# A change to a kernel

A Trainium2 kernel in raw Bass. Each change is traced through the code before it is run; then its result is given, and at the end why.

## The inputs

From the reference program:

~~~python
kernel_name = 'mk_xattn_ffn_d1_seqx_r8_02cea0'
~~~

The reference program's inputs, by name, type and shape:

~~~text
x: float32 [32, 56, 128]
ctx_1024: float32 [32, 1500, 128]
L0_xattn_Wq: float32 [128, 128]
L0_xattn_bq: float32 [128]
L0_xattn_Wk: float32 [128, 128]
L0_xattn_bk: float32 [128]
L0_xattn_Wv: float32 [128, 128]
L0_xattn_bv: float32 [128]
L0_ffn_Wq: float32 [16, 64, 128]
L0_ffn_Wk: float32 [16, 64, 128]
L0_ffn_Wv: float32 [8, 64, 128]
L0_ffn_Ws: float32 [16, 8, 128]
L0_ffn_Wd: float32 [16, 8, 128]
L0_ffn_Wo: float32 [8, 128, 64]
~~~

## The kernel

This version passes the check below. Parts that the changes do not touch are left out, as marked.

~~~python
from contextlib import ExitStack
import concourse.bass as bass
from concourse import mybir
F32 = mybir.dt.float32
F16 = mybir.dt.float16
BF16 = mybir.dt.bfloat16
ALU = mybir.AluOpType
ACT = mybir.ActivationFunctionType
AX = mybir.AxisListType
P = 128
BANK = 512
def xattn_ffn(
    nc: bass.Bass,
    x: bass.AP,
    ctx: bass.AP,
    wq: bass.AP,
    bq: bass.AP,
    wk: bass.AP,
    bk: bass.AP,
    wv: bass.AP,
    bv: bass.AP,
    fwq: bass.AP,
    fwk: bass.AP,
    fwv: bass.AP,
    fws: bass.AP,
    fwd: bass.AP,
    fwo: bass.AP,
    out: bass.AP,
):
    B, S, C = x.shape
    L = ctx.shape[1]
    H, DH, _ = fwq.shape
    E = fwv.shape[0]
    assert C == P and S == 56 and H == 16 and DH == 64 and E == 8
    NP = B // 2
    DEEP = 3
    RING = 2 * DEEP
    SLOT = 64
# ... lines 39 to 45 left out
    HG = H // 4
# ... lines 47 to 52 left out
    with es:
        def sb(name, shape, dt=F32):
            return es.enter_context(nc.sbuf_tensor(name, shape, dt))
        def sem(name):
            return es.enter_context(nc.semaphore(name))
        ps = es.enter_context(nc.psum_tensor("ps", [P, 8, BANK], F32))
        ident = sb("ident", [P, P])
# ... lines 60 to 63 left out
        diag_h = sb("diag_h", [P, HALF, H], F16)
        diag_e = sb("diag_e", [P, HALF, E // 2], F16)
        rank = sb("rank", [P, 32, E], F16)
        x_all = sb("x_all", [P, NP * C])
        y_all = sb("y_all", [P, NP * C])
        bv_all = sb("bv_all", [P, C])
        bq_col = sb("bq_col", [P, 1])
        bk_col = sb("bk_col", [P, 1])
# ... lines 72 to 74 left out
        wq_nat = sb("wq_nat", [P, C])
        wk_nat = sb("wk_nat", [P, C])
        wv_nat = sb("wv_nat", [P, C])
# ... lines 78 to 88 stand in the diff
        nat = [sb(f"nat{k}", [P, 2, TK * C], F16) for k in range(RING)]
        ctxT = [sb(f"ctxT{b}", [P, 2 * TK * P], F16) for b in range(2)]
        qk_cur = [sb(f"qk_cur{s}", [P, 2, 2 * S], F16) for s in range(DEEP)]
        tmax = sb("tmax", [P, 2, SLOT])
# ... lines 93 to 96 left out
        p16 = sb("p16", [P, 2, TK, 2, SLOT], F16)
        rden = sb("rden", [P, 1])
        aoT = sb("aoT", [P, 2, SLOT])
# ... lines 100 to 104 left out
        fwq_nat = sb("fwq_nat", [P, H // 2, C])
        fwk_nat = sb("fwk_nat", [P, H // 2, C])
        fwv_nat = sb("fwv_nat", [P, E // 2, C])
        fws_nat = sb("fws_nat", [P, C])
        fwd_nat = sb("fwd_nat", [P, C])
        fwo_nat = sb("fwo_nat", [P, E // 2, 2, DH])
        mT = sb("mT", [P, 2, H, C], F16)
        wg = sb("wg", [P, 4, 2, HG, E])
        fwvT = sb("fwvT", [P, E, DH])
        wo2 = sb("wo2", [P, E // 2, C])
# ... lines 115 to 121 stand in the diff
        m1 = sb("m1", [P, 32])
        eq1 = sb("eq1", [P, 32, E], F16)
        r1 = sb("r1", [P, 32, E], F16)
        s1 = sb("s1", [P, 32], F16)
        oh1 = sb("oh1", [P, 32, E], F16)
        g2 = sb("g2", [P, 32, E])
        m2 = sb("m2", [P, 32])
        eq2 = sb("eq2", [P, 32, E], F16)
        r2 = sb("r2", [P, 32, E], F16)
        s2 = sb("s2", [P, 32], F16)
        oh2 = sb("oh2", [P, 32, E], F16)
        chosen = sb("chosen", [P, 2 * NQ * HG, E], F16)
        mix = sb("mix", [P, NQ, HG, E])
        mixp = sb("mixp", [P, 2, NQ * 2, H], F16)
        n_dv, n_dm, n_pj = NQ * 2 * HALF * H, NQ * HG * HALF * E // 2, NQ * 2 * DH
        assert n_dv + n_dm + n_pj <= RING * TK * C
        dv = ctxf_all[:, 0:n_dv].bitcast(F16).rearrange("p (s k t h) -> p s k t h", s=2, k=NQ * 2, h=H)
        dm = ctxf_all[:, n_dv:n_dv + n_dm].bitcast(F16).rearrange("p (k r t j) -> p k r t j", k=NQ * HG, r=2, j=E // 2)
        pj = ctxf_all[:, n_dv + n_dm:n_dv + n_dm + n_pj].bitcast(F16).rearrange("p (s k d) -> p s k d", s=2, d=DH)
        smn = sb("smn", [P, 2 * K16])
        e_sb = sb("e_sb", [P, K16, 2, SLOT])
        rs = sb("rs", [P, K16 * 2])
        rinv = sb("rinv", [P, K16 * 2])
        eT = sb("eT", [P, K16, P])
# ... lines 146 to 157 stand in the diff
        d_out = sem("d_out")
        c_zero = sem("c_zero")
        c_id = sem("c_id")
# ... lines 161 to 163 left out
        ln_var = sem("ln_var")
        ln_rstd = sem("ln_rstd")
        ln_x = sem("ln_x")
# ... lines 167 to 174 stand in the diff
        fp_dve = sem("fp_dve")
        f_xh = sem("f_xh")
        f_xl = sem("f_xl")
        ln_sqrt = sem("ln_sqrt")
        w_pe = sem("w_pe")
# ... lines 180 to 182 left out
        qk_pe = sem("qk_pe")
        qk_hi = sem("qk_hi")
        qk_lo = sem("qk_lo")
        cq_d = sem("cq_d")
# ... lines 187 to 196 left out
        mred = sem("mred")
# ... lines 198 to 254 left out
        f_o = sem("f_o")
        f_y = sem("f_y")
        t_ = [sem(f"top_step{n}") for n in range(10)]
        def after(eng, s, value):
            if not isinstance(value, int) or value > 0:
                eng.wait_ge(s, value)
# ... lines 261 to 267 stand in the diff
            return not isinstance(pair, int) or 0 <= pair < NP
        def slot(s, off, b):
            return 2 * ((s + off) % DEEP) + b
        def turned(pair, b, c):
            first = isinstance(pair, int) and pair == 0
            return 6 * pair + (TURNS_0 if first else TURNS)[b][c]
        GW = B * S // NG
        block = es.enter_context(nc.Block())
        @block.sync
        def _(sp):
            for dst, src in ((wq_nat[:, :], wq), (wk_nat[:, :], wk), (bq_col[:, :], bq.rearrange("(d o) -> d o", o=1)),
                             (bk_col[:, :], bk.rearrange("(d o) -> d o", o=1)), (wv_nat[:, :], wv)):
                sp.dma_start(dst, src).then_inc(d_w, 16)
            sp.wait_ge(x_zero, 2)
            for h in range(2):
                for b in range(2):
                    sp.dma_start(x_all[SLOT * b:SLOT * b + S, 2 * GC * h:2 * GC * (h + 1)].rearrange("t (p c) -> t p c", c=C),
                                 x_v[b][:, NP // 2 * h:NP // 2 * (h + 1), :]).then_inc(d_x[h], 16)
            def load(k, n):
                sp.dma_start(ctxf[k][:, 0:RPP * C], ctx[n, 0:RPP * P, :].rearrange("(p r) c -> p (r c)", r=RPP)).then_inc(d_ctx[k], 16)
# ... lines 288 to 296 stand in the diff
                after(sp, natlo, n - RING + 1)
                after(sp, natlo2, n - RING + 1)
                flat = ctx.rearrange("n l c -> (n l) c")
                sp.dma_start(ctxf[k][:, 0:RPP * C],
                             flat[bass.ds(n * L, RPP * P), :].rearrange("(p r) c -> p (r c)", r=RPP)).then_inc(d_ctx[k], 16)
                sp.dma_start(ctxf[k][0:REST, RPP * C:], flat[bass.ds(n * L + RPP * P, REST), :]).then_inc(d_ctx[k], 16)
                sp.dma_start(ctxf[k][REST:P, RPP * C:], flat[bass.ds(n * L + L - DUP, DUP), :]).then_inc(d_ctx[k], 16)
            with sp.Fori(1, 2) as i:
                for k in range(RING):
                    next_load(k, RING * i + k)
            for dst, src in (
# ... lines 308 to 312 left out
                (fwo_nat[:, :, 0, :], fwo[0:E // 2].rearrange("e f d -> f e d")),
                (fwo_nat[:, :, 1, :], fwo[E // 2:E].rearrange("e f d -> f e d")),
            ):
                sp.dma_start(dst, src).then_inc(d_fw, 16)
            with sp.Fori(2, B // RING) as i:
                for k in range(RING):
                    next_load(k, RING * i + k)
            for n in range(RING * (B // RING), B):
                next_load(n % RING, n)
            with sp.Fori(0, NP) as i:
                after(sp, f_y, i + 1)
                for b in range(2):
                    sp.dma_start(out.rearrange("n t c -> (n t) c")[bass.ds(i * (2 * S) + b * S, S), :],
                                 y_all[SLOT * b:SLOT * b + S, bass.ds(i * C, C)]).then_inc(d_out, 16)
            sp.wait_ge(d_out, 32 * NP)
        @block.gpsimd
        def _(pool):
            pool.memset(x_all[:, 0:2 * GC], 0.0).then_inc(x_zero, 1)
            pool.memset(ident[:, :], 0.0).then_inc(c_id, 1)
            pool.wait_ge(c_id, 1)
            pool.affine_select(out=ident[:, :], in_=ident[:, :], compare_op=ALU.not_equal, fill=1.0, base=0,
# ... lines 334 to 341 left out
            for b in range(2):
                pool.memset(rows_of[SLOT * b:SLOT * b + SLOT, b, :], -1.0).then_inc(c_zero, 1)
            pool.wait_ge(c_zero, 9)
            for e in range(E):
                pool.memset(rank[:, :, e], float(E - e)).then_inc(c_zero, 1)
# ... lines 347 to 357 left out
            def keep(pair):
                after(pool, x2d, pair + 1)
                pool.tensor_copy(x_all[:, bass.ds(pair * C, C)], x2_cur[:, :]).then_inc(x2c, 1)
            def keep_moments(pair):
                after(pool, mvc, pair + 1)
                pool.tensor_copy(mv_all[:, bass.ds(pair * 2, 2)], mv_cur[:, :]).then_inc(mvd, 1)
            def queries(pair, s):
                if isinstance(pair, int):
                    pool.wait_ge(qk_lo, min(NG, pair // 4 + 1 if pair < 4 else NG))
# ... lines 367 to 378 stand in the diff
                k = slice(GC * g, GC * (g + 1))
                pool.tensor_tensor(x_all[:, k].rearrange("p (n c) -> p n c", c=C), x_all[:, k].rearrange("p (n c) -> p n c", c=C),
                                   bv_all[:, :].unsqueeze(1).broadcast_to((P, 4, C)), ALU.add).then_inc(c_xbv, 1)
            def step(u, s):
                if has(u - 1):
                    low_probs(2 * u - 2, 0, u - 1)
                if has(u - 3):
                    keep_moments(u - 3)
                if has(u - 1):
                    low_probs(2 * u - 1, 1, u - 1)
                if has(u + 1):
# ... lines 390 to 413 stand in the diff
            for u in range(DEEP * (NP // DEEP - 1), NP + 3):
                step(u, u % DEEP)
        @block.scalar
        def _(act):
            act.wait_ge(c_id, 2)
            act.copy(ident16[:, :], ident[:, :]).then_inc(c_cast, 1)
            for b in range(2):
                act.copy(diag_q[SLOT * b:SLOT * b + SLOT, :], ident[SLOT * b:SLOT * b + SLOT, SLOT * b:SLOT * b + S]).then_inc(c_cast, 1)
            for q in range(4):
                r = slice(32 * q, 32 * q + 32)
                cut = ident[r, 32 * q:32 * q + HALF].unsqueeze(2)
                act.copy(diag_h[r, :, :], cut.broadcast_to((32, HALF, H))).then_inc(c_cast, 1)
                act.copy(diag_e[r, :, :], cut.broadcast_to((32, HALF, E // 2))).then_inc(c_cast, 1)
            act.wait_ge(w_pe, 1)
            act.copy(wqk[:, :], ps[:, 0, 0:C]).then_inc(w_act, 1)
            act.copy(qk_bias[:, :], ps[:, 0, C:C + 1]).then_inc(w_act, 1)
            act.wait_ge(w_pe, 2)
            act.copy(wvT[:, :], ps[:, 1, 0:C]).then_inc(w_act, 1)
            def deviations(g):
# ... lines 433 to 438 stand in the diff
            def qk_evac(g):
                act.wait_ge(w_act, 2)
# ... lines 441 to 446 stand in the diff
                act.copy(nat[k][:, 0, :], ctxf[k][:, :]).then_inc(nathi, 1)
            def t_evac(n, pair, b):
                after(act, tfull, turned(pair, b, 1))
                after(act, st_done, n - 1)
                act.copy(ctxT[b][:, 8 * P:16 * P], ps[:, (3 * b + 1) % 2, :].bitcast(F16)).then_inc(tev_a, 1)
            def exps(b, pair):
# ... lines 453 to 455 left out
                               ps[:, 2 + 2 * b:4 + 2 * b, 0:6 * S], ACT.Exp).then_inc(expd, 1)
                after(act, dend, pair)
# ... lines 458 to 485 stand in the diff
            deviations(1)
            split_hi(0, 0, 0)
            x_evac(0)
            deviations(2)
            split_hi(1, 1, 0)
            qk_evac(0)
            t_evac(0, 0, 0)
            split_hi(2, 2, 0)
            t_evac(1, 0, 1)
# ... lines 495 to 497 left out
            for u in range(DEEP):
                step(u, u, 0)
            with act.Fori(1, NP // DEEP - 1) as i:
                for s in range(DEEP):
                    step(DEEP * i + s, s, i)
            for u in range(DEEP * (NP // DEEP - 1), NP):
                step(u, u % DEEP, u // DEEP)
            act.wait_ge(fp_pe, 1)
            act.mul(fwvT[:, :, :], ps[:, 0, :].rearrange("p (e d) -> p e d", e=E), PJ_UP).then_inc(fp_act, 1)
            act.wait_ge(fp_pe, 2)
            for g in range(2):
                last = act.copy(wg[:, :, g, :, :].rearrange("p a b e -> p b a e"),
# ... lines 510 to 512 left out
            act.copy(wo2[:, :, :], ps[:, 2, :].rearrange("p (j f) -> p j f", f=C)).then_inc(fp_act, 1)
            mT_v = mT[:, 0, :, :].rearrange("p (a k h) c -> p h a k c", a=2, h=2)
            for h2 in range(2):
                act.wait_ge(fp_pe, 4 + h2)
                for a in range(2):
                    last = act.copy(mT_v[:, h2, a, :, :], ps[:, 4 * h2 + a, :].rearrange("p (k c) -> p k c", c=C))
# ... lines 519 to 521 left out
            def xnT_evac(i):
                after(act, f_xnT, i + 1)
                after(act, f_s, i)
                act.copy(xnT[:, 0:2 * S].rearrange("p (b t) -> p b t", b=2),
                         ps[:, 5, 0:P].rearrange("p (b t) -> p b t", b=2)[:, :, 0:S]).then_inc(f_xnTe, 1)
                act.copy(xn16[:, 0, :].rearrange("p (b t) -> p b t", b=2),
                         ps[:, 5, 0:P].rearrange("p (b t) -> p b t", b=2)[:, :, 0:S]).then_inc(f_xh, 1)
            def gates_out(i):
                after(act, f_g, i + 1)
                after(act, f_top, i)
                act.copy(g_sb[:, :, :].rearrange("p (g q n) e -> p q g (n e)", g=2, q=NQ),
# ... lines 533 to 537 left out
            def exps(i, b):
# ... lines 539 to 542 left out
                for k in range(K16):
                    last = act.activation(e_sb[:, k, b, 0:S], ps[:, b, S * k:S * k + S], ACT.Exp,
# ... lines 545 to 551 stand in the diff
                    act.mul(vT[:, :, :, 0:S], ps[:, 6:8, 0:8 * S].rearrange("p b (t h) -> p h b t", h=8),
                            1.0 / (MIX_UP * PJ_UP)).then_inc(f_vte, 1)
                if front:
# ... lines 555 to 557 left out
                    act.copy(pj[:, 0, :, :], ps[:, 3, :].rearrange("p (q d) -> p q d", d=DH)).then_inc(f_pje, 1)
                if back:
                    after(act, f_et, i)
                    after(act, f_pv, i - 1)
                    act.copy(eT[:, :, :].rearrange("p (a k) n -> p a (k n)", a=2), ps[:, 0:2, :]).then_inc(f_ete, 1)
                if front:
                    after(act, f_tr, i + 1)
                    after(act, f_d, i)
                    act.copy(mixp[:, 0, :, :], ps[:, 2, 0:P].rearrange("p (q h) -> p q h", h=H)).then_inc(f_tre, 1)
                if back:
                    after(act, f_vv, i)
                    after(act, f_pv, i - 1)
                    act.copy(v_sb[:, :, :].rearrange("p (a h) d -> p a (h d)", a=2), ps[:, 4:6, :]).then_inc(f_vve, 1)
                if front:
# ... lines 572 to 576 left out
                if nxt:
                    xnT_evac(i + 1)
                if back:
                    after(act, f_a, i - 1)
                    for b in range(2):
                        k = slice(K16 * b, K16 * b + K16)
                        after(act, f_nrm, 2 * i - 1 + b)
                        act.copy(ah[:, k, 0, :], attnf[:, k, :]).then_inc(f_ahi, 1)
                if nxt:
                    gates_out(i + 1)
                if front:
# ... lines 588 to 593 stand in the diff
                    act.copy(aT[:, :, :, 0:S],
                             ps[:, 4, 0:8 * S].rearrange("p (b t j) -> p j b t", b=2, j=E // 2)).then_inc(f_ae, 1)
                if front:
                    exps(i, 1)
            act.wait_ge(c_zero, 21)
# ... lines 599 to 618 stand in the diff
                    last = dve.bn_stats(bst_all[:, n, :], x_all[:, C * n:C * n + C])
                last.then_inc(ln_bn, 1)
                dve.wait_ge(ln_bn, g + 1)
                for n in range(4 * g, 4 * g + 4):
                    last = dve.bn_aggr(mv_all[:, 2 * n:2 * n + 2], bst_all[:, n, :])
                last.then_inc(ln_mv, 1)
                dve.wait_ge(ln_mv, g + 1)
                dve.tensor_scalar(st_ve[:, 4 * g:4 * g + 4], mv_all[:, :].rearrange("p (n k) -> p n k", k=2)[:, 4 * g:4 * g + 4, 1],
                                  EPS, None, ALU.add).then_inc(ln_var, 1)
            def ln_scale(g):
                dve.wait_ge(ln_sqrt, g + 1)
                dve.reciprocal(st_rstd[:, 4 * g:4 * g + 4], st_std[:, 4 * g:4 * g + 4]).then_inc(ln_rstd, 1)
            def ln_apply(g):
                dve.wait_ge(ln_rstd, g + 1)
                for n in range(4 * g, 4 * g + 4):
                    last = dve.tensor_scalar(y_all[:, C * n:C * n + C], x_all[:, C * n:C * n + C], mv_all[:, 2 * n:2 * n + 1],
                                             st_rstd[:, n:n + 1], ALU.subtract, ALU.mult)
                last.then_inc(ln_x, 1)
            def qk_low(g):
# ... lines 638 to 648 stand in the diff
                                  ALU.subtract).then_inc(natlo, 1)
            def t_evac(n, pair, b, c):
                after(dve, tfull, turned(pair, b, c))
                after(dve, st_done, n - 1)
                dve.tensor_copy(ctxT[b][:, 8 * P * c:8 * P * (c + 1)], ps[:, (3 * b + c) % 2, :].bitcast(F16)).then_inc(tev_d, 1)
            def tile_max(n, pair, b):
                after(dve, st_done, n + 1)
                after(dve, tmT, pair)
                dve.tensor_reduce(tmax[:, b, 0:S], ps[:, 2 + 2 * b:4 + 2 * b, 0:6 * S].rearrange("p a (t q) -> p q a t", t=6),
                                  AX.XY, ALU.max).then_inc(tmx, 1)
# ... lines 659 to 664 stand in the diff
                dve.wait_ge(nsh, pair + 1)
                after(dve, shd, 2 * pair)
                dve.tensor_scalar(dg[:, 0, :], diag_q[:, :], nshift[:, 0:1], None, ALU.mult).then_inc(dghi, 1)
                dve.wait_ge(dghi, pair + 1)
                dve.scalar_tensor_tensor(dg[:, 1, :], diag_q[:, :], nshift[:, 0:1], dg[:, 0, :],
                                         op0=ALU.mult, op1=ALU.subtract).then_inc(dgr, 1)
# ... lines 671 to 677 left out
            def result(pair):
                after(dve, rdn, pair + 1)
                after(dve, x2c, pair)
                dve.wait_ge(c_xbv, 1 if isinstance(pair, int) and pair < 4 else NG)
                after(dve, prj, pair + 1)
                dve.scalar_tensor_tensor(x2_cur[:, :], ps[:, 6, 2 * P:3 * P], rden[:, 0:1],
                                         x_all[:, bass.ds(pair * C, C)], op0=ALU.mult, op1=ALU.add).then_inc(x2d, 1)
# ... lines 685 to 688 left out
                dve.wait_ge(bsd, pair + 1)
                after(dve, mvd, pair)
# ... lines 691 to 718 stand in the diff
                    t_evac(2 * u + 3, u + 1, 1, 0)
                if has(u - 2):
                    moments(u - 2)
                if has(u - 1):
                    sums_out(u - 1)
                    den_out(u - 1)
                if has(u + 2):
# ... lines 726 to 733 stand in the diff
            ln_scale(0)
            ln_apply(0)
            ln_stats(2)
            ln_scale(1)
# ... lines 738 to 763 stand in the diff
                    step(DEEP * i + s, s)
            for u in range(DEEP * (NP // DEEP - 1), NP + 2):
                step(u, u % DEEP)
# ... lines 767 to 774 left out
            dve.tensor_scalar(st_ve[:, :], mv_all[:, :].rearrange("p (n k) -> p n k", k=2)[:, :, 1], EPS, None, ALU.add).then_inc(l2a, 1)
# ... lines 776 to 778 left out
            def normalise(i):
                after(dve, f_xnT, i)
                dve.tensor_scalar(xn[:, :], x_all[:, bass.ds(i * C, C)], mv_all[:, bass.ds(i * 2, 1)],
                                  st_rstd[:, bass.ds(i, 1)], ALU.subtract, ALU.mult).then_inc(f_xn, 1)
            per8 = lambda t: t[:, :].unsqueeze(2).broadcast_to((P, 32, E))
            def top_two(i):
                after(dve, f_ge, i + 1)
                dve.tensor_reduce(m1[:, :], g_sb[:, :, :], AX.X, ALU.max).then_inc(t_[0], 1)
# ... lines 787 to 789 left out
                dve.tensor_tensor(r1[:, :, :], eq1[:, :, :], rank[:, :, :], ALU.mult).then_inc(t_[2], 1)
                dve.wait_ge(t_[2], i + 1)
                dve.tensor_reduce(s1[:, :], r1[:, :, :], AX.X, ALU.max).then_inc(t_[3], 1)
# ... lines 793 to 795 left out
                dve.scalar_tensor_tensor(g2[:, :, :], oh1[:, :, :], -3.0e38, g_sb[:, :, :], op0=ALU.mult, op1=ALU.add).then_inc(f_top, 1)
            def second(i):
                dve.wait_ge(f_top, i + 1)
                dve.tensor_reduce(m2[:, :], g2[:, :, :], AX.X, ALU.max).then_inc(t_[5], 1)
# ... lines 800 to 802 left out
                dve.tensor_tensor(r2[:, :, :], eq2[:, :, :], rank[:, :, :], ALU.mult).then_inc(t_[7], 1)
                dve.wait_ge(t_[7], i + 1)
                dve.tensor_reduce(s2[:, :], r2[:, :, :], AX.X, ALU.max).then_inc(t_[8], 1)
# ... lines 806 to 809 left out
                dve.tensor_tensor(chosen[:, :, :], oh1[:, :, :], oh2[:, :, :], ALU.add).then_inc(f_mo, 1)
            def mixing(i):
                after(dve, f_th, i + 1)
                dve.tensor_scalar(sg[:, :, :], th[:, :, :], 0.5 * MIX_UP, 0.5 * MIX_UP, ALU.mult, ALU.add).then_inc(f_sg, 1)
# ... lines 814 to 816 left out
                dve.tensor_tensor(mix[:, :, :, :].rearrange("p q n e -> p (q n) e"), sg[:, :, :], chosen[:, 0:NQ * HG, :],
                                  ALU.mult).then_inc(f_mix, 1)
# ... lines 819 to 824 left out
            def masks(i):
                dve.wait_ge(f_mo, i + 1)
                after(dve, f_a, i)
# ... lines 828 to 834 stand in the diff
                    after(dve, f_e, 2 * i)
                    dve.reciprocal(rinv[:, :], rs[:, :]).then_inc(f_ri, 1)
                if nxt:
                    normalise(i + 1)
                if front:
# ... lines 840 to 844 left out
                    dve.tensor_tensor(mixp[:, 1, :, :], ps[:, 2, 0:P].rearrange("p (q h) -> p q h", h=H), mixp[:, 0, :, :],
                                      ALU.subtract).then_inc(f_ml, 1)
                    for part in range(2):
                        if part == 1:
                            dve.wait_ge(f_ml, i + 1)
                        last = dve.tensor_tensor(dv[:, part, :, :, :],
                                                 mixp[:, part, :, :].unsqueeze(2).broadcast_to((P, 2 * NQ, HALF, H)),
                                                 diag_h[:, :, :].unsqueeze(1).broadcast_to((P, 2 * NQ, HALF, H)), ALU.mult)
                    last.then_inc(f_d, 1)
                if back:
# ... lines 855 to 857 left out
                    for b in range(2):
                        k = slice(K16 * b, K16 * b + K16)
                        dve.tensor_tensor(attnf[:, k, :], ps[:, 6 + b, :].rearrange("p (k d) -> p k d", d=DH),
                                          rinv[:, :].rearrange("p (k b) -> p b k", b=2)[:, b, :].unsqueeze(2).broadcast_to((P, K16, DH)),
                                          ALU.mult).then_inc(f_nrm, 1)
                if front:
                    after(dve, f_s, i + 1)
                    after(dve, f_e, 2 * i)
                    dve.tensor_reduce(smn[:, :], ps[:, 0:2, 0:8 * S].rearrange("p b (k j) -> p b k j", j=S), AX.X, ALU.min).then_inc(f_mx, 1)
                if nxt:
                    low_tokens(i + 1)
                if back:
                    after(dve, f_a, i - 1)
                    for b in range(2):
                        k = slice(K16 * b, K16 * b + K16)
                        dve.wait_ge(f_nrm, 2 * i - 1 + b)
                        dve.wait_ge(f_ahi, 2 * i - 1 + b)
# ... lines 875 to 884 stand in the diff
                    second(i + 1)
            dve.wait_ge(c_zero, 21)
            dve.wait_ge(c_cast, 11)
            dve.wait_ge(x2c, NP)
            normalise(0)
# ... lines 890 to 902 stand in the diff
            pe.wait_ge(d_w, 16 * NW)
            pe.matmul(ps[:, 0, 0:C], wq_nat[:, :], wk_nat[:, :], start=True, stop=True)
# ... lines 905 to 916 stand in the diff
                last.then_inc(xt_pe, 1)
# ... lines 918 to 924 stand in the diff
                    if c == 1:
                        after(pe, natlo, n + 1)
# ... lines 927 to 952 left out
            def max_turn(pair):
                after(pe, tmx, 2 * pair + 2)
                after(pe, mred, pair)
                pe.transpose(ps[:, 7, 0:P], tmax[:, :, :].rearrange("p b q -> p (b q)"), ident[:, :]).then_inc(tmT, 1)
            def shift(pair):
                after(pe, dgr, pair + 1)
                for a in range(2):
                    for part in range(2):
                        for b in range(2):
                            r = slice(SLOT * b, SLOT * b + SLOT)
                            o = ps[:, 2 + 2 * b + a, 0:6 * S].rearrange("p (t q) -> p t q", t=6)
                            last = pe.matmul(o, rows_of[r, b, :], dg[r, part, :].unsqueeze(1).broadcast_to((SLOT, 6, S)),
                                             start=False, stop=(part == 1), skip_group_check=True)
                last.then_inc(shd, 2)
            def values(n, pair, b, k):
# ... lines 968 to 970 left out
                o = ps[:, 6, SLOT * b:SLOT * b + S]
                for t in range(TK):
                    r = slice(0, P if t < TK - 1 else REST)
# ... lines 974 to 979 left out
            def denominator(pair):
                for part in range(2):
                    for t in range(TK):
                        r = slice(0, P if t < TK - 1 else REST)
# ... lines 984 to 986 left out
            def project(pair):
                after(pe, aor, pair + 1)
# ... lines 989 to 1036 stand in the diff
            pe.wait_ge(c_cast, 1)
            pe.wait_ge(w_act, 3)
            pe.wait_ge(bkq_out, 1)
            turn(0, 0, 0, (0,))
            x_qk(0)
# ... lines 1042 to 1046 left out
            for u in range(DEEP):
                step(u, u)
            with pe.Fori(1, NP // DEEP) as i:
                for s in range(DEEP):
                    step(DEEP * i + s, s)
            for u in range(DEEP * (NP // DEEP), NP):
                step(u, u % DEEP)
# ... lines 1054 to 1056 left out
            for k in range(E // 2):
                last = pe.transpose(ps[:, 0, P * k:P * k + P], fwv_nat[:, k, :], ident[:, :])
            last.then_inc(fp_pe, 1)
            pe.transpose(ps[:, 1, 0:P], fws_nat[:, :], ident[:, :])
            pe.transpose(ps[:, 1, P:2 * P], fwd_nat[:, :], ident[:, :]).then_inc(fp_pe, 1)
            pe.wait_ge(expd, 4 * NP - 2)
            for j in range(E // 2):
                last = pe.transpose(ps[:, 2, P * j:P * j + P], fwo_nat[:, j, :, :].rearrange("p r d -> p (r d)"), ident[:, :])
# ... lines 1065 to 1079 left out
            def xn_turn(i):
                after(pe, f_xn, i + 1)
                after(pe, f_vve, i - 1)
                pe.transpose(ps[:, 5, 0:P], xn[:, :], ident[:, :]).then_inc(f_xnT, 1)
# ... lines 1084 to 1099 left out
            def iteration(i, front=True, back=True, nxt=True, old=True):
                if back:
# ... lines 1102 to 1113 left out
                if front:
                    after(pe, f_xnTe, i + 1)
                    after(pe, f_y, i - 2)
# ... lines 1117 to 1122 left out
                if back:
                    after(pe, f_e, 2 * i)
                    for k in range(K16):
                        last = pe.transpose(ps[:, k // 4, P * (k % 4):P * (k % 4) + P],
                                            e_sb[:, k, :, :].rearrange("p b j -> p (b j)"), ident[:, :])
# ... lines 1128 to 1130 left out
                    after(pe, f_xh, i + 1 if front else i)
                    after(pe, f_xl, i + 1 if front else i)
                    for k in range(8):
                        last = pe.transpose(ps[:, 4 + k // 4, P * (k % 4):P * (k % 4) + P],
                                            vT[:, k, :, :].rearrange("p b t -> p (b t)"), ident[:, :])
                    last.then_inc(f_vv, 1)
                if front:
                    after(pe, f_mix, i + 1)
                    after(pe, f_ge, i + 1)
                    for h4 in range(4):
                        for e4 in range(4):
                            o = ps[32 * e4:32 * e4 + 32, 2, 0:P].rearrange("p (q a h) -> p q a h", q=NQ, a=2)
                            first = 8 * (h4 % 2) + h4 // 2
                            last = pe.matmul(o[:, :, :, first:first + 7:2], ident[:, 32 * h4:32 * h4 + 32],
# ... lines 1145 to 1155 left out
                if back:
# ... lines 1157 to 1159 left out
                    for half in range(2):
                        for hg in range(HG):
                            for h4 in range(4):
                                for b in range(2):
                                    r = slice(SLOT * b, SLOT * b + SLOT)
                                    last = pe.matmul(ps[32 * h4:32 * h4 + 32, 6 + b, 256 * half + 64 * hg:256 * half + 64 * hg + 64],
                                                     eT[r, HG * half + hg, 32 * h4:32 * h4 + 32],
                                                     v_sb[r, 4 * hg + h4, :], start=True, stop=True)
                    last.then_inc(f_pv, 1)
                if front:
# ... lines 1170 to 1177 left out
                if nxt:
                    xn_turn(i + 1)
                    gates(i + 1)
                if old:
                    after(pe, f_ae, i - 1)
                    if front:
# ... lines 1184 to 1192 stand in the diff
                    after(pe, f_vve, i)
                    for q in range(NQ):
                        if q % 2 == 0:
# ... lines 1196 to 1209 left out
            iteration(0, back=False, old=False)
            iteration(1, old=False)
            with pe.Fori(2, NP - 1) as i:
                iteration(i)
            iteration(NP - 1, nxt=False)
            iteration(NP, front=False, nxt=False)
            iteration(NP + 1, front=False, back=False, nxt=False)
# ... lines 1217 to 1236 left out
~~~

## The check

Each version is built for the chip and then run in the instruction-level simulator with its race detector on. The run must end, and the outputs must be finite and agree with the reference within bounds. A version can fail by a data race, a semaphore race, a deadlock, NaN or inf, wrong values, a read of memory that it has not written, or a refusal by the build. The simulator fills memory that was never written with NaN and refuses most reads of bytes that still belong to an earlier tile. The race detector takes semaphore waits and drains, with what follows from them, as order. Queue order serves between TensorE's matmuls and transposes, except in the row-tile case below; on another engine it does not order a compute instruction's write after an earlier compute instruction's read, whatever the distance. It also counts as data races, when nothing orders them, two engines on one PSUM bank and 32-partition quadrant, reads included; two matmuls from different row tiles of one tiling mode into one bank and quadrant; and two Pool instructions in which different Q7 cores both read or both write the same 16 partitions, the cores being counted from each operand's start partition. A wait on an engine's compute instruction covers its earlier compute instructions. Most reads of SBUF or PSUM bytes last written under another tensor's name are refused, padding included.

## Change 1, to the kernel above

~~~diff
--- before.py
+++ after.py
@@ -78,11 +78,10 @@
         wqk = sb("wqk", [P, C])
         qk_bias = sb("qk_bias", [P, 1])
         wvT = sb("wvT", [P, C])
-        xn1T = sb("xn1T", [P, B * S])
+        xn1T = sb("xn1T", [P, B * S + SLOT - S])
         qk_all = sb("qk_all", [P, 2, B * S], F16)
         bk_rep = sb("bk_rep", [P, C])
-        bkq = sb("bkq", [P, C + 1])
-        cq_x = sb("cq_x", [P, NP])
+        bkq = sb("bkq", [P, 2])
         cq = sb("cq", [P, NP])
         ctxf_all = sb("ctxf_all", [P, RING * TK * C])
         ctxf = [ctxf_all[:, TK * C * k:TK * C * (k + 1)] for k in range(RING)]
@@ -115,7 +114,7 @@
         xn = sb("xn", [P, C])
         xnT = sb("xnT", [P, 2 * S + 4])
         xn16 = sb("xn16", [P, 2, 2 * S], F16)
-        z = xn1T[:, :].rearrange("p (h n) -> p h n", h=H)
+        z = xn1T[:, 0:B * S].rearrange("p (h n) -> p h n", h=H)
         g_sb = sb("g_sb", [P, 32, E])
         th = sb("th", [P, NQ * HG, E])
         sg = sb("sg", [P, NQ * HG, E])
@@ -146,12 +145,12 @@
         vT = sb("vT", [P, H // 2, 2, SLOT])
         v_sb = sb("v_sb", [P, H, DH])
         attnf = sb("attnf", [P, 2 * K16, DH])
-        xbk_of = [t[:, 8 * r:8 * r + 8, :].rearrange("p k d -> p (k d)") for t in (v_sb, attnf) for r in range(2)]
         ah = sb("ah", [P, 2 * K16, 2, DH], F16)
         aT = sb("aT", [P, E // 2, 2, SLOT])
         d_x = [sem(f"d_x{h}") for h in range(2)]
         d_bv = sem("d_bv")
         x_zero = sem("x_zero")
+        x_pad = sem("x_pad")
         d_w = sem("d_w")
         d_fw = sem("d_fw")
         d_ctx = [sem(f"d_ctx{k}") for k in range(RING)]
@@ -167,8 +166,6 @@
         c_bk = sem("c_bk")
         pe_bk = sem("pe_bk")
         bkq_out = sem("bkq_out")
-        xbk = sem("xbk")
-        cq_r = sem("cq_r")
         c_xbv = sem("c_xbv")
         fp_pe = sem("fp_pe")
         fp_act = sem("fp_act")
@@ -261,7 +258,7 @@
         NW, NFW = 5, 7
         NG = 4
         GC = NP * C // NG
-        T_BANK, Q_BANK = (2, 6, 6, 6), (7, 6, 6, 6)
+        T_BANK, Q_BANK = (2, 6, 7, 7), (7, 6, 7, 7)
         TURNS = ((1, 2, 4), (3, 5, 6))
         TURNS_0 = ((1, 2, 3), (4, 5, 6))
         def has(pair):
@@ -288,9 +285,8 @@
                 sp.dma_start(ctxf[k][0:REST, RPP * C:], ctx[n, RPP * P:L, :]).then_inc(d_ctx[k], 16)
                 sp.dma_start(ctxf[k][REST:P, RPP * C:], ctx[n, L - DUP:L, :]).then_inc(d_ctx[k], 16)
             load(0, 0)
-            load(1, 1)
             sp.dma_start(bv_all[:, :], bv.rearrange("(o d) -> o d", o=1).broadcast_to((P, C))).then_inc(d_bv, 16)
-            for k in range(2, RING):
+            for k in range(1, RING):
                 load(k, k)
             def next_load(k, n):
                 after(sp, nathi, n - RING + 1)
@@ -367,12 +363,6 @@
                 after(pool, qkc, pair)
                 after(pool, st_done, 2 * pair - 2 * DEEP + 2)
                 pool.tensor_copy(qk_cur[s][:, :, :], qk_all[:, :, bass.ds(pair * (2 * S), 2 * S)]).then_inc(qkc, 1)
-            def bias_products(g):
-                pool.wait_ge(bkq_out, 1)
-                pool.wait_ge(ln_x, g + 1)
-                k = slice(GC * g, GC * (g + 1))
-                pool.tensor_tensor(xbk_of[g].rearrange("p (n c) -> p n c", c=C), y_all[:, k].rearrange("p (n c) -> p n c", c=C),
-                                   bkq[:, 0:C].unsqueeze(1).broadcast_to((P, 4, C)), ALU.mult).then_inc(xbk, 1)
             def add_bv(g):
                 pool.wait_ge(ln_x, g + 1)
                 pool.wait_ge(d_bv, 16)
@@ -390,24 +380,19 @@
                     low_rows(2 * u + 3, slot(s, 1, 1))
                 if has(u + 2):
                     queries(u + 2, (s + 2) % DEEP)
+                    if isinstance(u, int) and 0 < u < DEEP:
+                        add_bv(u + 1)
                     low_rows(2 * u + 4, slot(s, 2, 0))
                 if has(u - 2):
                     keep(u - 2)
-            bias_products(0)
             low_rows(0, 0)
             low_rows(1, 1)
+            add_bv(0)
             queries(1, 1)
             low_rows(2, 2)
-            step(0, 0)
-            bias_products(1)
-            add_bv(0)
-            bias_products(2)
-            step(1, 1)
-            bias_products(3)
             add_bv(1)
-            step(2, 2)
-            add_bv(2)
-            add_bv(3)
+            for u in range(DEEP):
+                step(u, u)
             with pool.Fori(1, NP // DEEP - 1) as i:
                 for s in range(DEEP):
                     step(DEEP * i + s, s)
@@ -433,6 +418,7 @@
                 act.wait_ge(ln_var, g + 1)
                 act.sqrt(st_std[:, 4 * g:4 * g + 4], st_ve[:, 4 * g:4 * g + 4]).then_inc(ln_sqrt, 1)
             def x_evac(g):
+                act.wait_ge(x_pad, 1)
                 act.wait_ge(xt_pe, g + 1)
                 act.copy(xn1T[:, GW * g:GW * (g + 1)].rearrange("p (n t) -> p n t", t=S),
                          ps[:, T_BANK[g], :].rearrange("p (n t) -> p n t", t=SLOT)[:, :, 0:S]).then_inc(xt_act, 1)
@@ -441,6 +427,8 @@
                 act.wait_ge(qk_pe, g + 1)
                 act.activation(qk_all[:, 0, GW * g:GW * (g + 1)], ps[:, Q_BANK[g], 0:GW], ACT.Identity,
                                bias=qk_bias[:, 0:1]).then_inc(qk_hi, 1)
+                act.wait_ge(bkq_out, 1)
+                act.activation(cq[:, 4 * g:4 * g + 4], ps[:, Q_BANK[g], GW:GW + 4], ACT.Identity, bias=bkq[:, 1:2]).then_inc(cq_d, 1)
             def split_hi(n, k, turn):
                 act.wait_ge(d_ctx[k], 48 * (turn + 1))
                 after(act, pvd, n - RING + 1)
@@ -458,28 +446,25 @@
                 act.activation(p16[:, 0, :, b, 0:S].rearrange("p (a t) q -> p a t q", a=2),
                                ps[:, 2 + 2 * b:4 + 2 * b, 0:6 * S].rearrange("p a (t q) -> p a t q", t=6), ACT.Exp).then_inc(expd, 1)
             def step(u, s, i):
-                start = isinstance(u, int) and u == 0
+                start = isinstance(u, int)
+                if start and u == 0:
+                    x_evac(1)
+                if start and 0 < u < DEEP:
+                    qk_evac(u + 1)
                 if has(u + 1):
                     t_evac(2 * u + 2, u + 1, 0)
-                if start:
-                    x_evac(1)
+                if start and u == 0:
+                    qk_evac(1)
                 if has(u + 2):
                     split_hi(2 * u + 4, slot(s, 2, 0), i + (s + 2) // DEEP)
-                if start:
-                    qk_evac(1)
                 if has(u):
                     exps(0, u)
-                if start:
-                    x_evac(2)
+                if start and u < DEEP - 1:
+                    x_evac(u + 2)
                 if has(u + 1):
                     t_evac(2 * u + 3, u + 1, 1)
-                if start:
-                    qk_evac(2)
                 if has(u):
                     exps(1, u)
-                if start:
-                    x_evac(3)
-                    qk_evac(3)
                 if has(u + 2):
                     split_hi(2 * u + 5, slot(s, 2, 1), i + (s + 2) // DEEP)
             deviations(0)
@@ -545,7 +530,7 @@
                                           bias=smn[:, K16 * b + k:K16 * b + k + 1], scale=-1.0,
                                           accum_out=rs[:, 2 * k + b:2 * k + b + 1])
                 last.then_inc(f_e, 1)
-            def iteration(i, front=True, back=True, nxt=True):
+            def iteration(i, front=True, back=True, nxt=True, old=True):
                 if back:
                     after(act, f_vt, i)
                     after(act, f_vv, i - 1)
@@ -588,6 +573,9 @@
                     exps(i, 0)
                 if nxt:
                     half_turns(i + 1)
+                if old:
+                    after(act, f_o, i - 1)
+                    act.copy(y_all[:, bass.ds((i - 2) * C, C)], ps[:, 3, 0:C]).then_inc(f_y, 1)
                 if back:
                     after(act, f_a, i)
                     after(act, f_o, i - 1)
@@ -599,20 +587,22 @@
             xnT_evac(0)
             gates_out(0)
             half_turns(0)
-            iteration(0, back=False)
-            iteration(1)
+            iteration(0, back=False, old=False)
+            iteration(1, old=False)
             with act.Fori(2, NP - 1) as i:
                 iteration(i)
             iteration(NP - 1, nxt=False)
             iteration(NP, front=False, nxt=False)
+            iteration(NP + 1, front=False, back=False, nxt=False)
         @block.vector
         def _(dve):
             v3 = lambda t: t[:, :].rearrange("p (n c) -> p n c", c=C)
             dve.memset(x_all[:, 2 * GC:], 0.0).then_inc(x_zero, 1)
+            dve.memset(xn1T[:, :], 0.0).then_inc(x_pad, 1)
             dve.wait_ge(d_w, 16 * NW)
             dve.tensor_copy(bk_rep[:, :], bk_col[:, 0:1].broadcast_to((P, C))).then_inc(c_bk, 1)
             dve.wait_ge(w_pe, 3)
-            dve.tensor_copy(bkq[:, :], ps[:, 5, 0:C + 1]).then_inc(bkq_out, 1)
+            dve.tensor_copy(bkq[:, :], ps[:, 5, 0:2]).then_inc(bkq_out, 1)
             def ln_stats(g):
                 dve.wait_ge(d_x[g // 2], 32)
                 for n in range(4 * g, 4 * g + 4):
@@ -638,11 +628,6 @@
                 dve.wait_ge(qk_hi, g + 1)
                 dve.scalar_tensor_tensor(qk_all[:, 1, GW * g:GW * (g + 1)], ps[:, Q_BANK[g], 0:GW], qk_bias[:, 0:1],
                                          qk_all[:, 0, GW * g:GW * (g + 1)], op0=ALU.add, op1=ALU.subtract).then_inc(qk_lo, 1)
-            def key_bias(g):
-                dve.wait_ge(xbk, g + 1)
-                dve.tensor_reduce(cq_x[:, 4 * g:4 * g + 4], xbk_of[g].rearrange("p (n c) -> p n c", c=C), AX.X, ALU.add).then_inc(cq_r, 1)
-                dve.wait_ge(cq_r, g + 1)
-                dve.tensor_scalar(cq[:, 4 * g:4 * g + 4], cq_x[:, 4 * g:4 * g + 4], bkq[:, C:C + 1], None, ALU.add).then_inc(cq_d, 1)
             def split_lo(n, k):
                 after(dve, nathi, n + 1)
                 dve.tensor_tensor(nat[k][:, 1, 0:7 * C], ctxf[k][:, 0:7 * C], nat[k][:, 0, 0:7 * C],
@@ -659,6 +644,7 @@
             def shifts(pair):
                 after(dve, tmT, pair + 1)
                 dve.tensor_reduce(m_q[:, :], ps[:, 7, 0:P], AX.X, ALU.max).then_inc(mred, 1)
+                dve.wait_ge(cq_d, pair // 4 + 1 if isinstance(pair, int) and pair < 4 else NG)
                 dve.wait_ge(mred, pair + 1)
                 dve.scalar_tensor_tensor(nshift[:, :], m_q[:, :], cq[:, bass.ds(pair, 1)], cq[:, bass.ds(pair, 1)],
                                          op0=ALU.add, op1=ALU.subtract).then_inc(nsh, 1)
@@ -691,28 +677,28 @@
             def moments(pair):
                 dve.bn_aggr(mv_cur[:, :], bst[:, :]).then_inc(mvc, 1)
             def step(u, s):
-                start = isinstance(u, int) and u == 0
+                start = isinstance(u, int) and u < DEEP
                 if has(u):
                     tile_max(2 * u, u, 0)
+                if start and u > 0:
+                    qk_low(u + 1)
                 if has(u - 2):
                     result(u - 2)
                     spread(u - 2)
                 if has(u):
                     tile_max(2 * u + 1, u, 1)
-                if start:
-                    ln_scale(3)
-                    ln_apply(3)
+                if start and u < 2:
+                    ln_scale(u + 2)
+                    ln_apply(u + 2)
                 if has(u + 1):
                     t_evac(2 * u + 2, u + 1, 0, 0)
                 if has(u):
                     shifts(u)
-                if start:
+                if start and u == 0:
                     qk_low(1)
                 if has(u + 1):
                     split_lo(2 * u + 3, slot(s, 1, 1))
                     t_evac(2 * u + 2, u + 1, 0, 2)
-                if start:
-                    qk_low(2)
                 if has(u - 2):
                     moments_ready(u - 2)
                 if has(u + 1):
@@ -726,8 +712,6 @@
                     split_lo(2 * u + 4, slot(s, 2, 0))
                 if has(u + 1):
                     t_evac(2 * u + 3, u + 1, 1, 2)
-                if start:
-                    qk_low(3)
             dve.wait_ge(bkq_out, 1)
             ln_stats(0)
             ln_stats(1)
@@ -738,26 +722,19 @@
             ln_apply(1)
             split_lo(0, 0)
             t_evac(0, 0, 0, 0)
-            ln_scale(2)
-            ln_apply(2)
-            t_evac(0, 0, 0, 2)
+            ln_stats(3)
             qk_low(0)
             dve.wait_ge(qk_lo, 1)
             dve.tensor_copy(qk_cur[0][:, :, :], qk_all[:, :, 0:2 * S]).then_inc(qkc, 1)
+            t_evac(0, 0, 0, 2)
             split_lo(1, 1)
             t_evac(1, 0, 1, 0)
-            key_bias(0)
-            ln_stats(3)
             t_evac(1, 0, 1, 2)
             split_lo(2, 2)
             dve.wait_ge(c_cast, 3)
             dve.wait_ge(c_zero, 5)
-            step(0, 0)
-            step(1, 1)
-            key_bias(1)
-            key_bias(2)
-            step(2, 2)
-            key_bias(3)
+            for u in range(DEEP):
+                step(u, u)
             dve.wait_ge(cq_d, NG)
             with dve.Fori(1, NP // DEEP - 1) as i:
                 for s in range(DEEP):
@@ -828,7 +805,7 @@
                 dve.tensor_tensor(dm[:, :, :, :, :].rearrange("p k r t j -> p (k r) t j"),
                                   chosen[:, NQ * HG:, :].rearrange("p k (r j) -> p (k r) j", r=2).unsqueeze(2).broadcast_to((P, 2 * NQ * HG, HALF, E // 2)),
                                   diag_e[:, :, :].unsqueeze(1).broadcast_to((P, 2 * NQ * HG, HALF, E // 2)), ALU.mult).then_inc(f_dm, 1)
-            def iteration(i, front=True, back=True, nxt=True, old=True):
+            def iteration(i, front=True, back=True, nxt=True):
                 if front:
                     mixing(i)
                 if back:
@@ -875,10 +852,6 @@
                         dve.tensor_tensor(ah[:, k, 1, :], attnf[:, k, :], ah[:, k, 0, :], ALU.subtract).then_inc(f_alo, 1)
                 if nxt:
                     top_two(i + 1)
-                if old:
-                    after(dve, f_o, i - 1)
-                    dve.tensor_tensor(y_all[:, bass.ds((i - 2) * C, C)], ps[:, 3, 0:C], x_all[:, bass.ds((i - 2) * C, C)],
-                                      ALU.add).then_inc(f_y, 1)
                 if front:
                     masks(i)
                 if nxt:
@@ -890,13 +863,12 @@
             low_tokens(0)
             top_two(0)
             second(0)
-            iteration(0, back=False, old=False)
-            iteration(1, old=False)
+            iteration(0, back=False)
+            iteration(1)
             with dve.Fori(2, NP - 1) as i:
                 iteration(i)
             iteration(NP - 1, nxt=False)
             iteration(NP, front=False, nxt=False)
-            iteration(NP + 1, front=False, back=False, nxt=False)
         @block.tensor
         def _(pe):
             pe.wait_ge(c_id, 2)
@@ -905,12 +877,12 @@
             pe.matmul(ps[:, 0, C:C + 1], wk_nat[:, :], bq_col[:, :], start=True, stop=True).then_inc(w_pe, 1)
             pe.transpose(ps[:, 1, 0:C], wv_nat[:, :], ident[:, :]).then_inc(w_pe, 1)
             pe.wait_ge(c_bk, 1)
-            pe.matmul(ps[:, 5, 0:C], bk_rep[:, :], wq_nat[:, :], start=True, stop=True)
-            pe.matmul(ps[:, 5, C:C + 1], bk_rep[:, :], bq_col[:, :], start=True, stop=True).then_inc(w_pe, 1)
+            pe.matmul(ps[:, 5, 0:1], wq_nat[:, :], bk_col[:, :], start=True, stop=True)
+            pe.matmul(ps[:, 5, 1:2], bk_rep[:, :], bq_col[:, :], start=True, stop=True).then_inc(w_pe, 1)
             def x_turn(g):
                 pe.wait_ge(ln_x, g + 1)
                 if g >= 2:
-                    pe.wait_ge(qk_lo, g)
+                    pe.wait_ge(mred, g - 1)
                 for k in range(4):
                     n = 4 * g + k
                     last = pe.transpose(ps[:, T_BANK[g], P * k:P * k + P], y_all[:, C * n:C * n + C], ident[:, :])
@@ -918,7 +890,14 @@
             def x_qk(g):
                 pe.wait_ge(w_act, 1)
                 pe.wait_ge(xt_act, g + 1)
-                pe.matmul(ps[:, Q_BANK[g], 0:GW], wqk[:, :], xn1T[:, GW * g:GW * (g + 1)], start=True, stop=True).then_inc(qk_pe, 1)
+                pe.matmul(ps[:, Q_BANK[g], 0:GW], wqk[:, :], xn1T[:, GW * g:GW * (g + 1)], start=True, stop=True)
+                pe.wait_ge(bkq_out, 1)
+                for k in range(4):
+                    for b in range(2):
+                        n = 8 * g + 2 * k + b
+                        last = pe.matmul(ps[SLOT * b:SLOT * b + SLOT, Q_BANK[g], GW + k:GW + k + 1], xn1T[:, S * n:S * n + SLOT],
+                                         bkq[:, 0:1], start=True, stop=True)
+                last.then_inc(qk_pe, 1)
             def turn(n, b, k, chunks=(0, 1, 2)):
                 after(pe, nathi, n + 1)
                 for c in chunks:
@@ -989,48 +968,46 @@
                 after(pe, rdn, pair + 1)
                 pe.matmul(ps[:, 6, 2 * P:3 * P], aoT[:, :, :].rearrange("p b q -> p (b q)"), wvT[:, :], start=True, stop=True).then_inc(prj, 1)
             def step(u, s):
-                start = isinstance(u, int) and u == 0
+                start = isinstance(u, int) and u < DEEP
                 if has(u):
-                    if not start:
+                    if not (start and u == 0):
                         scores(2 * u, u, s, 0)
+                if start and u > 0:
+                    x_qk(u + 1)
                 if has(u + 1):
                     turn(2 * u + 2, 0, slot(s, 1, 0), (0,))
                 if has(u):
                     scores(2 * u + 1, u, s, 1)
-                if start:
+                if start and u == 0:
                     x_turn(1)
                 if has(u + 1):
                     turn(2 * u + 2, 0, slot(s, 1, 0), (1,))
                 if has(u - 1):
-                    if isinstance(u, int) and u == 1:
-                        pe.wait_ge(qk_lo, NG)
+                    if start and u == 1:
+                        pe.wait_ge(qk_lo, 2)
+                        pe.wait_ge(cq_d, 2)
                     values(2 * u - 2, u - 1, 0, slot(s, -1, 0))
                 if has(u):
+                    if start:
+                        pe.wait_ge(qk_lo, 1 if u == 0 else u + 2)
+                        pe.wait_ge(cq_d, 1 if u == 0 else u + 2)
                     max_turn(u)
                 if has(u - 1):
                     values(2 * u - 1, u - 1, 1, slot(s, -1, 1))
-                if start:
+                if start and u == 0:
                     x_qk(1)
                 if has(u + 1):
                     turn(2 * u + 3, 1, slot(s, 1, 1), (0,))
-                if start:
-                    x_turn(2)
-                if has(u + 1):
                     turn(2 * u + 2, 0, slot(s, 1, 0), (2,))
                 if has(u):
                     shift(u)
-                if start:
-                    x_qk(2)
+                if start and u < 2:
+                    x_turn(u + 2)
                 if has(u - 1):
                     denominator(u - 1)
                 if has(u + 1):
                     turn(2 * u + 3, 1, slot(s, 1, 1), (1,))
-                if start:
-                    x_turn(3)
-                if has(u + 1):
                     turn(2 * u + 3, 1, slot(s, 1, 1), (2,))
-                if start:
-                    x_qk(3)
                 if has(u - 1):
                     project(u - 1)
             x_turn(0)
@@ -1184,9 +1161,10 @@
                         after(pe, f_z2e, i + 1)
                     else:
                         after(pe, f_y, i - 2)
+                    pe.matmul(ps[:, 3, 0:C], ident[:, :], x_all[:, bass.ds((i - 2) * C, C)], start=True, stop=False)
                     for j in range(E // 2):
                         last = pe.matmul(ps[:, 3, 0:C], aT[:, j, :, :].rearrange("p b t -> p (b t)"), wo2[:, j, :],
-                                         start=(j == 0), stop=(j == E // 2 - 1))
+                                         start=False, stop=(j == E // 2 - 1))
                     last.then_inc(f_o, 1)
                 if back:
                     after(pe, f_dm, i)
~~~

### Trace

1. Hunks in order.
- `xn1T` grows by `SLOT - S` = 8 columns; `bkq` shrinks to [P, 2]; `cq_x`, `xbk_of`, `xbk`, `cq_r` go; `z` keeps `B * S` columns; `x_pad` is new.
- `T_BANK` (2,6,7,7), `Q_BANK` (7,6,7,7).
- SP: the `bv_all` load moves ahead of `load(1, 1)`.
- Pool: `bias_products` goes; `add_bv` is rescheduled.
- ACT: `x_evac` waits on `x_pad`; `qk_evac` writes `cq` from PSUM; `step` is reordered; the `y_all` copy from bank 3 arrives.
- DVE: memset of `xn1T`; `key_bias` goes; `shifts` waits on `cq_d`; the prologue is reordered; the final add goes.
- PE: two one-column matmuls into bank 5; `x_turn` waits on `mred`; `x_qk` gains eight matmuls; the residual becomes an identity matmul.

2. Sizes. `cq[:, 4 * g:4 * g + 4]` over NG = 4 gives NP = 16, B = 32, GW = 448, GC = 512. Columns `GW:GW + 4` are 448..451, inside a bank. For g = 3, n = 31 reads `xn1T[:, 1736:1800]`, and the width is 1792 + 8 = 1800. It fits exactly.

3. The overhang. For g = 0, n = 7 reads columns 392..455, eight of them in group 1's range. The memset writes them first, and PE is ordered after it through `x_pad`, `x_evac`, `xt_act`. Can `x_evac(g + 1)` overwrite them during the read? `x_evac(1)` follows ACT's `qk_evac(0)`, which waits `qk_pe` 1, now incremented on the last small matmul. ACT's order is step 0: `x_evac(1)`, `qk_evac(1)`, `x_evac(2)`; step 1: `qk_evac(2)`, `x_evac(3)`; step 2: `qk_evac(3)`. Every `x_evac(g + 1)` comes after a wait on `qk_pe` g + 1, so the write follows the read.

4. Accumulation bits. Each small matmul has `start=True, stop=True`. The Trainium skill, "PSUM — Partial Sum Buffer", states that this clears bits and not data, so columns 0..447 survive. All contract over 128 rows, so they are one row tile, and queue order serves. `bkq[:, 0]` is `wq_nat` transposed times `bk_col`, and `bkq[:, 1]` is the scalar bk·bq on every partition, the same sums as the old reduction.

5. ACT schedule bounds. `start` is now true in the tail too, but `0 < u < DEEP` and `u < DEEP - 1` are false there. `cq_d` counts 1 to 4, matching NG.

6. Bank 7 against `max_turn`. PE step 0 waits `qk_lo` 1 and `cq_d` 1 before `max_turn(0)`; step 1 waits 3, step 2 waits 4, after `x_qk(2)` and `x_qk(3)`. `x_turn(2)` waits `mred` 1 and `x_turn(3)` waits `mred` 2, the reads of bank 7 by `shifts`. `x_qk(g)` waits `xt_act` g + 1, covering `x_evac`'s read. Bank 6: `values(0)` in step 1 waits `qk_lo` 2 and `cq_d` 2. PE is kept apart from both readers.

7. Cycles. DVE `ln_scale(2)` needs `deviations(2)`, which needs `ln_stats(2)`, early. DVE `qk_low(2)` in step 1 needs `x_qk(2)`, `x_evac(2)`, `x_turn(2)`, `mred` 1 and `ln_x` 3, all from DVE step 0. `shifts(0..2)` wait `cq_d` 1. `ln_scale(3)` in step 1 needs `deviations(3)`; its call is not printed. Pool `add_bv(2)` and `add_bv(3)` in steps 1 and 2 wait `ln_x` 3 and 4, raised in DVE steps 0 and 1. `result(0)` waits `c_xbv` 1. No printed cycle appears.

8. The two readers of `Q_BANK[g]`. `qk_evac(g)` issues the activation with `.then_inc(qk_hi, 1)`, then `act.wait_ge(bkq_out, 1)`, long satisfied, then the new activation reading `ps[:, Q_BANK[g], GW:GW + 4]` on all 128 partitions. `qk_low(g)` is `dve.wait_ge(qk_hi, g + 1)` followed by a read of `ps[:, Q_BANK[g], 0:GW]`. In the passing version, `qk_hi` followed ACT's only read of that bank. Now one more ACT read comes after the increment. Does anything order it against DVE's read?

9. DVE after ACT, g = 0. That needs a wait on `cq_d` 1 or on a later ACT instruction. The DVE prologue runs `split_lo(0, 0)` (`nathi` 1, from `split_hi(0, 0, 0)`, before `qk_evac(0)`), `t_evac(0, 0, 0, 0)` (`tfull` 1, `st_done` −1 skipped), `ln_stats(3)`, `qk_low(0)`. `tfull` 1 comes from `turn(0, 0, 0, (0,))`, which precedes `x_qk(0)` on PE and so cannot depend on `qk_evac(0)`. `t_evac(0, 0, 0, 2)`, which might have carried a later ACT event, now stands after `qk_low(0)`. DVE's first wait on `cq_d` is in `shifts(0)`. The `def qk_low(g):` line is followed directly by the printed `qk_hi` wait, so no hidden line intervenes.

10. ACT after DVE. The `cq` activation waits on `w_act`, `qk_pe` and `bkq_out` only; there is no wait on `qk_lo`. The two reads are unordered both ways. The same skill page states that ScalarE and VectorE reads of one bank and quadrant collide even on disjoint columns, and the check counts this as a data race. Bank 7, all four quadrants, g = 0.

11. Later groups. `qk_low(1)` follows `shifts(0)`, which waits `cq_d` 1 only, so bank 6 has the same gap. `qk_low(2)` and `qk_low(3)` follow `tile_max`, whose `st_done` comes from `scores`, issued before `x_qk(u + 1)`; these are open as well.

12. Anything earlier? The `bkq` copy waits `w_pe` 3 and reads bank 5 columns 0..1, both written. The `xn1T` memset is the first access. The `d_bv` wait is unchanged. The body of `scores` is left out.

13. The moved output. ACT copies bank 3 after `f_o` i − 1. ACT's later `pj` copy of bank 3 and PE's wait `after(pe, f_y, i - 2)` keep their counts: `old` runs for i = 2..17, giving `f_y` 16 = NP. In trip NP + 1 `front` is false and PE waits `f_y` 15. With `front` true it waits `f_z2e` i + 1, an ACT event issued after the previous trip's copy. The identity matmul opens the group with `start=True`; its read of `x_all` follows `keep` through DVE's `x2c` wait and `f_xn`. DVE formerly read bank 3 and ACT does now; the intermediate writers of bank 3 are left out.

14. Weighing. No printed operand is illegal and space shrinks. The unordered ACT and DVE reads of bank 7 in `qk_evac(0)` and `qk_low(0)` exist on every schedule and come in the prologue, ahead of the output-phase changes. The forecast is a data race, a PSUM bank conflict.

Verdict before the run: it fails with a data race (chance of passing: 5 in 100).

### Result

The version failed with a data race.

~~~text
PsumBankConflict: PSUM bank conflict (core 0): DVE READ(ps) and the earlier Activation READ(ps) both use PSUM bank 7, partitions 0-31, and nothing orders them: the earlier instruction is Activation instruction #22 and engine DVE is only synchronized with Activation instructions through #21.
Prior Instruction I-741 : ACT Activation wait:S[bkq_out]>=1 out=[dt.float32@cq_set:[[16, 128], [1, 4]]] in=[dt.float32@ps_set+4032:[[4096, 128], [1, 4]], dt.float32@bkq_set+1:[[2, 128], [1, 1]], 1, 0] func=ActivationFunctionType.Identity  update:S[cq_d]++1
Current Instruction I-1381 : DVE TensorScalarPtr wait:S[qk_hi]>=1 out=[dt.float16@qk_all_set+1792:[[3584, 128], [1, 448]]] in=[dt.float32@ps_set+3584:[[4096, 128], [1, 448]], dt.float32@qk_bias_set:[[1, 128], [1, 1]], dt.float16@qk_all_set:[[3584, 128], [1, 448]]] op0=AluOpType.add reverse0=False op1=AluOpType.subtract reverse1=False apply_transpose=False is_tensor_scalar_addr=False is_scalar_tensor_tensor=True is_tensor_tensor_scan=False negate_second_output=False  update:S[qk_lo]++1
~~~

## Trying a fix

Steps 8 to 11 of the trace found it: Activation #22, I-741, is the `cq` read of bank 7 in `qk_evac(0)`, and I-1381 is the read in `qk_low(0)`, synchronized through #21 by `qk_hi`. `qk_low(g)`, shared by all groups, has to wait for `cq_d`.

~~~diff
--- before.py
+++ after.py
@@ -627,4 +627,5 @@
             def qk_low(g):
                 dve.wait_ge(qk_hi, g + 1)
+                dve.wait_ge(cq_d, g + 1)
                 dve.scalar_tensor_tensor(qk_all[:, 1, GW * g:GW * (g + 1)], ps[:, Q_BANK[g], 0:GW], qk_bias[:, 0:1],
                                          qk_all[:, 0, GW * g:GW * (g + 1)], op0=ALU.add, op1=ALU.subtract).then_inc(qk_lo, 1)
~~~

`cq_d` at g + 1 comes from the second ACT read of `Q_BANK[g]`, so both ACT reads precede DVE's in all four groups. That activation additionally needs only `bkq_out`, which DVE raised long before, so no cycle is added and no count changes. The remaining risk is a later fault, hidden until now, in the moved output copy or in left-out lines; the printed waits there look complete. Chance of passing: 84 in 100.

The patched version passed the check.

The run confirms the patch: with the wait on `cq_d`, the version passes the check; it was not run on a chip. It cures the fault, giving up only the overlap of the `cq` read with `qk_low(g)`, which the shared bank forbids. The `qk_hi` wait beside it is now redundant. A `qk_lo` wait before the `cq` activation would order the pair the other way; that is not run. The try counts two ACT reads of `Q_BANK[g]`, which holds for g = 0 only: for g = 1 to 3 `T_BANK[g]` is the same bank, so `x_evac(g)` reads it too and the `cq` read is the third. It is still the last of them before `qk_low(g)`, so the wait covers all. The forecast's view of left-out lines was a guess.

## Why change 1 failed

The deciding rule is in the check and agrees with the Trainium skill, "PSUM — Partial Sum Buffer": two engines on one bank and quadrant collide, even when both read and the columns are disjoint. In the passing kernel the activation carrying `qk_hi` was ScalarE's last read of the bank before `qk_low`, which protected these lines.

A chip would be harmed when the two reads overlap in time: the same page reports a `PSUM_COLLISION` error and mostly wrong data for colliding readers. A chip run of this kernel is not run.

The trace in hindsight. Steps 8 to 10 decided it and named the bank, the two readers and g = 0.

Step 8 is false in "ACT's only read of that bank": with `T_BANK` (2, 6, 6, 6) and `Q_BANK` (7, 6, 6, 6), `x_evac(g)` also read bank 6 for g = 1 to 3. The `qk_hi` activation was ScalarE's last read of the bank before `qk_low(g)`.

Step 7 is loose in "all from DVE step 0": that holds for `mred` 1 and `ln_x` 3 only, since `x_turn(2)` and `x_qk(2)` are TensorE's and `x_evac(2)` is ScalarE's.

Step 11's gaps for g = 1 to 3 were not tested on their own; the patched version closes them too, since `qk_low(g)` is shared. Step 11 rested on the unprinted `scores`, and step 13 guessed where `f_z2e` is raised. The patched version's pass settles, for the simulator, the doubts over `deviations(3)` and the writers of bank 3.

To carry over. When a read of a PSUM bank is added on an engine whose semaphore hands that bank to another engine, check that the other engine waits, directly or through another engine, for an increment of the new read or of a later compute instruction or drain of its engine, or that the new read itself waits, directly or through another engine, for the other engine's access. This holds wherever the two share a quadrant of the bank, even for disjoint columns and read against read.
